# A change to a kernel

A Trainium2 kernel in raw Bass. Each change is traced through the code before it is run; then its result is given, and at the end why.

## The inputs

The reference program's inputs, by name, type and shape:

~~~text
L0_attn_hidden_states: float32 [16, 256, 128]
L0_attn_in_proj_w: float32 [128, 512]
L0_attn_conv_w: float32 [256, 4]
L0_attn_conv_b: float32 [256]
L0_attn_x_proj_w: float32 [256, 96]
L0_attn_dt_proj_w: float32 [64, 256]
L0_attn_dt_proj_b: float32 [256]
L0_attn_dt_ln_w: float32 [64]
L0_attn_b_ln_w: float32 [16]
L0_attn_c_ln_w: float32 [16]
L0_attn_A_log: float32 [256, 16]
L0_attn_D_skip: float32 [256]
L0_attn_out_proj_w: float32 [256, 128]
L0_attn_input_ln_w: float32 [128]
L0_attn_pre_moe_ln_w: float32 [128]
L0_attn_gate_w: float32 [128, 512]
L0_attn_up_w: float32 [128, 512]
L0_attn_down_w: float32 [512, 128]
L0_ffn_w1s: float32 [128, 512]
L0_ffn_w2s: float32 [128, 512]
L0_ffn_w3s: float32 [512, 128]
L0_ffn_W1: float32 [8, 128, 512]
L0_ffn_W2: float32 [8, 128, 512]
L0_ffn_W3: float32 [8, 512, 128]
L0_ffn_Wg: float32 [128, 8]
L0_c: float32 [16, 128]
L0_wmod: float32 [128, 768]
~~~

## The kernel

This version passes the check below. Parts that the changes do not touch are left out, as marked.

~~~python
from contextlib import ExitStack
import numpy as np
import concourse.bass as bass
from concourse import mybir
F32 = mybir.dt.float32
BF16 = mybir.dt.bfloat16
U32 = mybir.dt.uint32
I32 = mybir.dt.int32
ALU = mybir.AluOpType
ACT = mybir.ActivationFunctionType
AX = mybir.AxisListType.X
P = 128
B, S, D = 16, 256, 128
DI, NS, R, K = 256, 16, 64, 4
FF = 512
NE = 8
GB = 2
G = B // GB
GT = GB * S
TG = GT // P
NT = B * S // P
H = DI // P
FC = FF // P
XP = R + 2 * NS
BC = 2 * NS
REG = B * S + P
SPARE = NE * REG
TILES = NT + NE
EPS_LN, EPS_RMS = 1e-5, 1e-6
RING_A, RING_X, RING_H, RING_C, RING_P = 4, 2, 2, 2, 2
POOL_N = (1, 3, 5, 7, 9, 11, 13, 15)
WEIGHTS = 16 * 21
POOL_SETUP, DVE_SETUP = 25, 18
GATE_ROWS = 9
A_LINKS, C_LINKS = 12, 16
def positive(eng, sem, value):
    if not (isinstance(value, int) and value <= 0):
        eng.wait_ge(sem, value)
def build(nc, io, out):
    ctx = ExitStack()
    with ctx:
        def sb(name, shape, dt=F32):
            return ctx.enter_context(nc.sbuf_tensor(name, shape, dt))
        names = (
# ... lines 45 to 47 left out
            "a0_full", "a1_full", "c0_full", "c1_full",
            "a_dve", "a_act", "a_mv", "a_rstd", "a_xn", "a_h", "a_sq", "a_ln", "a_rms", "a_hn", "a_xpad", "a_conv",
            "a_zs", "a_silu", "a_proj_copy", "a_proj_ms", "a_proj_rs", "a_dtn", "a_parts", "a_dtnt", "bc_parts",
            "a_relu", "a_soft", "dt_ready", "u_ready",
            "b_full", "c_full", "c_copied", "da_ready", "bx_done", "h_done", "hc_dve", "hc_pool", "nsum_done",
            "c_dve", "c_act", "y_read", "yg_ready", "hid_ready", "c_sq", "c_ln", "c_rms", "c_hn", "c_silu", "c_prod",
            "c_sum", "c_scaled", "x2_ready", "c_mv", "c_rstd", "c_n2", "c_h2t", "c_h2tok", "c_eq", "c_onehot",
            "c_counts", "c_slot", "scattered", "c_gelu", "c_sprod", "c_gated", "base_ready",
# ... lines 56 to 59 left out
        s = {n: ctx.enter_context(nc.semaphore(n)) for n in names}
# ... lines 61 to 76 left out
        neg_a = sb("neg_a", [P, H, NS])
        conv_w, conv_b = sb("conv_w", [P, H, K]), sb("conv_b", [P, H])
# ... lines 79 to 85 left out
        SHARED = 2 * NE * FF
# ... lines 87 to 96 left out
        PAD = K - 1 + S
        xpad = part(H * GB * PAD).rearrange("p (h b t) -> p h b t", h=H, b=GB)
        conv = part(H * GT).rearrange("p (h b t) -> p h b t", h=H, b=GB)
# ... lines 100 to 112 left out
        NKEEP = 2 * H * GT
# ... lines 114 to 118 left out
        da = sb("da", [P, RING_A, H, GB, S])
# ... lines 120 to 156 left out
        bank = [ctx.enter_context(nc.psum_tensor(f"bank{i}", [P, 512], F32)) for i in range(8)]
        BB, BCC, Y, AW, CW = bank[0], bank[1], bank[2:4], bank[4:6], bank[6:8]
        xs_rows = nc.dram_tensor("xs_rows", (SPARE + P, D), F32, kind="Internal").ap()
        ys_rows = nc.dram_tensor("ys_rows", (TILES * P, D), F32, kind="Internal").ap()
        A_FREED = [("a_h", 1, 1), ("a_ln", 1, 1), ("a_xpad", 2, 1), ("a_xpad", 2, 2), ("a_zs", 2, 1), ("a_zs", 2, 2),
                   ("a_proj_copy", 1, 1), ("a_dtnt", 1, 1), ("bc_parts", 1, 1), ("a_relu", 2, 1), ("a_relu", 2, 2)]
        C_FREED = [("hid_ready", 1, 1), ("c_ln", 1, 1), ("c_silu", 4, 1), ("c_silu", 4, 2), ("c_prod", 4, 1),
# ... lines 164 to 174 left out
        def filled(eng, chain, uses, i, j):
            in_group = (len(uses) + 1 - i % 2) // 2
            eng.wait_ge(s[f"{chain}{i % 2}_full"], j * in_group + i // 2 + 1)
        A_XNT, A_SSQ, A_X, A_Z, A_PROJ, A_DTT, A_BCT, A_DT = 0, 1, 2, 4, 6, 7, 8, 9
# ... lines 179 to 188 left out
        def apart(eng):
            eng.wait_ge(s["pool_setup"], POOL_SETUP)
        def hc_of(g, n):
# ... lines 192 to 194 left out
            return s["hc_dve"], g * len(dve_n) + dve_n.index(n) + 1
        def back(g, n, k):
            g, n = (g, n - k) if n >= k else (g - 1, n - k + NS)
            return None if isinstance(g, int) and g < 0 else (g, n)
        def wait_hc(eng, step):
            if step is not None:
                eng.wait_ge(*hc_of(*step))
        def groups(eng, body):
            body(0, 0, True, False)
            with eng.Fori(0, (G - 2) // 2) as i:
                body(2 * i + 1, 1, True, True)
                body(2 * i + 2, 0, True, True)
            body(G - 1, (G - 1) % 2, False, True)
# ... lines 208 to 210 left out
            def load(dst, src, sem):
                sp.dma_start(dst, src).then_inc(s[sem], 16)
# ... lines 213 to 272 left out
        def _(pool):
# ... lines 274 to 307 left out
            def scan(g, q, n):
                if n not in POOL_N:
                    return
                pool.wait_ge(s["c_copied"], g * NS + n + 1)
                pool.wait_ge(s["h_done"], g * NS + n + 1)
                positive(pool, s["nsum_done"], g * NS + n - RING_P + 1)
                pool.tensor_tensor(hc[:, n % RING_P], hs[:, n % RING_H],
                                   cs[:, n % RING_C].unsqueeze(1).broadcast_to([P, H, GT]), ALU.mult)\
                    .then_inc(s["hc_pool"], 1)
            def c_scatter(j):
                apart(pool)
                pool.wait_ge(s["c_slot"], j + 1)
                pool.wait_ge(s["c_h2tok"], j + 1)
                for t in range(TG):
                    pool.indirect_dma_start(out=xs_rows, out_offset=bass.IndirectOffsetOnAxis(ap=slot[:, t:t + 1], axis=0),
                                            in_=h2_tok[:, t, :], in_offset=None).then_inc(s["scattered"], 16)
            def body(g, q, has_a, has_c):
                for n in range(NS):
                    scan(g, q, n)
                    if has_c and n == 14:
                        c_scatter(g - 1)
            groups(pool, body)
            c_scatter(G - 1)
            pool.wait_ge(s["tail_idx"], 1)
            for e in range(NE):
                pool.indirect_dma_start(out=xs_rows, out_offset=bass.IndirectOffsetOnAxis(ap=tail[:, e:e + 1], axis=0),
                                        in_=zeros[:, :], in_offset=None).then_inc(s["tails_out"], 16)
            def store(i, r):
                pool.wait_ge(s["yo"], 2 * i + r + 1)
# ... lines 337 to 344 left out
            for t in range(NT):
                pool.indirect_dma_start(out=y_rows[:, t, :], out_offset=None, in_=ys_rows,
                                        in_offset=bass.IndirectOffsetOnAxis(ap=gidx[:, t:t + 1], axis=0))\
                    .then_inc(s[f"gathered{t // TG}"], 16)
        @block.tensor
        def _(pe):
# ... lines 351 to 369 left out
            def a_take(i, j):
                take(pe, A_FREED, i, j)
                return AW[i % 2]
            def c_take(i, j):
                take(pe, C_FREED, i, j)
                return CW[i % 2]
            def a_xnt(j):
                pe.wait_ge(s["a_xn"], j + 1)
                w = a_take(A_XNT, j)
                for t in range(TG):
                    last = pe.transpose(w[:, t * P:(t + 1) * P], xn[:, t, :], ident[:, :])
                last.then_inc(s["a0_full"], 1)
            def a_ssq(j):
                pe.wait_ge(s["a_sq"], j + 1)
                mm(a_take(A_SSQ, j)[:, :], ones[:, :], sq_a, start=True, stop=True).then_inc(s["a1_full"], 1)
            def a_in(j, first):
                pe.wait_ge(s["a_hn"], j + 1)
                for h in range(2):
                    c = h if first == A_X else 2 + h
                    mm(a_take(first + h, j)[:, :], w_in[:, c * P:(c + 1) * P], hn, start=True, stop=True)\
                        .then_inc(s[f"a{h}_full"], 1)
            def a_proj(j, q):
                pe.wait_ge(s["a_silu"], j + 1)
                w = a_take(A_PROJ, j)
                for t in range(TG):
                    for h in range(H):
                        last = mm(w[:, t * XP:(t + 1) * XP], xs_[:, q, h, t * P:(t + 1) * P], w_xp[:, h, :],
                                  start=(h == 0), stop=(h == H - 1))
                last.then_inc(s["a0_full"], 1)
            def a_dtbc_t(j):
                apart(pe)
                pe.wait_ge(s["a_dtn"], j + 1)
                w = a_take(A_DTT, j)
                for t in range(TG):
                    last = pe.transpose(w[0:R, t * P:(t + 1) * P], dtn[:, t, :], ident[:, :])
                last.then_inc(s["a1_full"], 1)
                pe.wait_ge(s["a_parts"], j + 1)
                wb = a_take(A_BCT, j)[:, :].bitcast(BF16)
                for t in range(TG):
                    last = pe.transpose(wb[0:3 * BC, t * P:(t + 1) * P], parts_tok[:, t, :], identb[:, :])
                last.then_inc(s["a0_full"], 1)
            def a_dt(j):
                pe.wait_ge(s["a_dtnt"], j + 1)
                for h in range(H):
                    mm(a_take(A_DT + h, j)[:, :], w_dt[:, h * P:(h + 1) * P], dtn_t[0:R, :], start=True, stop=True)\
                        .then_inc(s[f"a{(A_DT + h) % 2}_full"], 1)
            def run_a(n, j, q):
                if n == 3:
                    a_xnt(j)
                    a_ssq(j)
                if n == 5:
                    a_in(j, A_X)
                    a_in(j, A_Z)
                if n == 8:
                    a_proj(j, q)
                if n == 11:
                    a_dtbc_t(j)
                if n == 12:
                    a_dt(j)
            def c_out(j):
                pe.wait_ge(s["yg_ready"], j + 1)
                w = c_take(C_OUT, j)
                for h in range(H):
                    last = mm(w[:, :], w_out[:, h, :], yt[:, h, :], start=(h == 0), stop=(h == H - 1))
                last.then_inc(s["c0_full"], 1)
            def c_ssq(j):
                pe.wait_ge(s["c_sq"], j + 1)
                mm(c_take(C_SSQ, j)[:, :], ones[:, :], tmp_c[:, :], start=True, stop=True).then_inc(s["c1_full"], 1)
            def c_pair(j, use, w, f, rhs):
                for k in range(2):
                    mm(c_take(use + k, j)[:, :], w[:, (f + k) * P:(f + k + 1) * P], rhs, start=True, stop=True)\
                        .then_inc(s[f"c{(use + k) % 2}_full"], 1)
            def c_down(j):
                pe.wait_ge(s["c_prod"], j * FC + FC)
                w = c_take(C_DOWN, j)
                for f in range(FC):
                    last = mm(w[:, :], w_down[:, f, :], prod_c[:, f, :], start=(f == 0), stop=(f == FC - 1))
                last.then_inc(s["c0_full"], 1)
            def c_ogt(j):
                pe.wait_ge(s["c_scaled"], j + 1)
                w = c_take(C_OGT, j)
                for t in range(TG):
                    last = pe.transpose(w[:, t * P:(t + 1) * P], act_c[:, 0, t * P:(t + 1) * P], ident[:, :])
                last.then_inc(s["c1_full"], 1)
            def c_n2t(j):
                pe.wait_ge(s["c_n2"], j + 1)
                w = c_take(C_N2T, j)
                for t in range(TG):
                    last = pe.transpose(w[:, t * P:(t + 1) * P], n2[:, t, :], ident[:, :])
                last.then_inc(s["c0_full"], 1)
            def c_back_logit(j):
                pe.wait_ge(s["c_h2t"], j + 1)
                w = c_take(C_BACK, j)
                for t in range(TG):
                    last = pe.transpose(w[:, t * P:(t + 1) * P], h2_t[:, t * P:(t + 1) * P], ident[:, :])
                last.then_inc(s["c1_full"], 1)
                w = c_take(C_LOGIT, j)
                for t in range(TG):
                    last = mm(w[:, t * NE:(t + 1) * NE], h2_t[:, t * P:(t + 1) * P], w_route[:, :], start=True, stop=True)
                last.then_inc(s["c0_full"], 1)
            def c_rank(j):
                pe.wait_ge(s["c_onehot"], j + 1)
                w = c_take(C_RANK, j)
                oh = onehot[:, :, :].rearrange("p t e -> p (t e)")
                mm(w[:, 0:TG * NE], tri[:, :], oh, start=True, stop=True)
                mm(w[:, TG * NE:2 * TG * NE], onesb[:, :], oh, start=True, stop=True).then_inc(s["c1_full"], 1)
            def c_shared(j):
                pe.wait_ge(s["c_sprod"], j * FC + FC)
                w = c_take(C_SHARED, j)
                for t in range(TG):
                    for f in range(FC):
                        last = mm(w[:, t * D:(t + 1) * D], prod_c[:, f, t * P:(t + 1) * P], w3s[:, f, :],
                                  start=(f == 0), stop=(f == FC - 1))
                last.then_inc(s["c0_full"], 1)
            def run_c(n, j):
                if n == 2:
                    c_out(j)
                if n == 3:
                    c_ssq(j)
                if n == 5:
                    pe.wait_ge(s["c_hn"], j + 1)
                    c_pair(j, C_G01, w_gate, 0, tmp_c[:, :])
                if n == 6:
                    c_pair(j, C_U01, w_up, 0, tmp_c[:, :])
                    c_pair(j, C_G23, w_gate, 2, tmp_c[:, :])
                if n == 7:
                    c_pair(j, C_U23, w_up, 2, tmp_c[:, :])
                if n == 8:
                    c_down(j)
                if n == 9:
                    c_ogt(j)
                if n == 10:
                    c_n2t(j)
                if n == 11:
                    c_back_logit(j)
                    c_pair(j, C_V01, w1s, 0, h2_t[:, :])
                if n == 12:
                    c_pair(j, C_W01, w2s, 0, h2_t[:, :])
                    c_pair(j, C_V23, w1s, 2, h2_t[:, :])
                if n == 13:
                    c_pair(j, C_W23, w2s, 2, h2_t[:, :])
                    c_rank(j)
                if n == 14:
                    c_shared(j)
            def sum_state(g, n):
                wait_hc(pe, (g, n))
                if n == 0:
                    positive(pe, s["y_read"], g)
                for h in range(H):
                    last = mm(Y[h][:, :], ident[:, :], hc[:, n % RING_P, h, :], start=(n == 0), stop=(n == NS - 1))
                last.then_inc(s["nsum_done"], 1)
            def rows(g, q, n):
                if n == 0:
                    pe.wait_ge(s["bc_parts"], g + 1)
                positive(pe, s["bx_done"], g * NS + n)
                mm(BB[:, :], sel[:, n:n + 1].broadcast_to([3 * BC, P]), parts_t[:, q, :], start=True, stop=True)\
                    .then_inc(s["b_full"], 1)
                positive(pe, s["c_copied"], g * NS + n)
                mm(BCC[:, :], sel[:, NS + n:NS + n + 1].broadcast_to([3 * BC, P]), parts_t[:, q, :],
                   start=True, stop=True).then_inc(s["c_full"], 1)
            def body(g, q, has_a, has_c):
                for n in range(NS):
                    if n + 1 < NS:
                        rows(g, q, n + 1)
                    elif has_a:
                        rows(g + 1, 1 - q, 0)
                    step = back(g, n, 2)
                    if step is not None:
                        sum_state(*step)
                    if has_a:
                        run_a(n, g + 1, 1 - q)
                    if has_c:
                        run_c(n, g - 1)
            for n in range(NS):
                run_a(n, 0, 0)
            rows(0, 0, 0)
            groups(pe, body)
            sum_state(G - 1, NS - 2)
            sum_state(G - 1, NS - 1)
            for n in range(NS):
                run_c(n, G - 1)
            XT_B, PT_B, DOWN_B = bank[0], bank[1], bank[2]
            UP1, UP2 = bank[3:5], bank[5:7]
            def e_transpose(i, r):
                pe.wait_ge(s[f"xt_in{r}"], 16 * i + 16)
                positive(pe, s["ext"], 2 * i + r)
                pe.transpose(XT_B[:, 0:P], xt[:, r, :], ident[:, :]).then_inc(s["xt_read"], 1)
            def e_up(i, r, w, banks, done, freed, e):
                positive(pe, s[freed], 2 * i + r - 1)
                mm(banks[r][:, :], ext[:, r, :], w[:, bass.ds(e, 1), :].rearrange("p o f -> p (o f)"),
                   start=True, stop=True).then_inc(s[done], 1)
            def e_prod_t(i, r):
                pe.wait_ge(s["prod_done"], 2 * i + r + 1)
                positive(pe, s["prodt"], 2 * i + r)
                for f in range(FC):
                    last = pe.transpose(PT_B[:, f * P:(f + 1) * P], pe_[:, r, f * P:(f + 1) * P], ident[:, :])
# ... lines 566 to 590 left out
            e_transpose(0, 0)
            e_step(0, 0, (0, 1), None)
            with pe.Fori(0, TILES // 2 - 1) as i:
                e_step(i, 1, (i + 1, 0), (i, 0))
                e_step(i + 1, 0, (i + 1, 1), (i, 1))
            L = TILES // 2 - 1
            e_step(L, 1, None, (L, 0))
            e_prod_t(L, 1)
            e_down(L, 1, expert_of(L, 1))
        @block.scalar
        def _(act):
            f = act.activation
            act.wait_ge(s["cond_in"], 32)
            f(c_silu[:, :], c_sb[:, :], ACT.Silu).then_inc(s["silu_c"], 1)
            act.wait_ge(s["silu_ct_ps"], 1)
            f(c_t[:, :], Y[0][:, 0:B], ACT.Copy).then_inc(s["silu_ct"], 1)
            act.wait_ge(s["weights_in"], WEIGHTS)
            f(neg_a[:, :, :], neg_a[:, :, :], ACT.Exp).then_inc(s["exp_a"], 1)
            act.wait_ge(s["pool_setup"], POOL_SETUP)
            act.wait_ge(s["dve_setup"], DVE_SETUP)
            link_a = chained(act, "a_act", 3)
            link_c = chained(act, "c_act", 1)
            def a_rstd(j):
                act.wait_ge(s["a_mv"], j + 1)
                link_a(j, f(rstd_a[:, :], mv_a[:, 1, :], ACT.Ln, scale=1.0 / D, bias=eps_ln[:, :]))
                f(rstd_a[:, :], rstd_a[:, :], ACT.Exp, scale=-0.5).then_inc(s["a_rstd"], 1)
            def a_h(j, q):
                filled(act, "a", A_FREED, A_XNT, j)
                positive(act, s["hid_ready"], j - 1)
                for b in range(GB):
                    last = f(h_t[:, q, b * S:(b + 1) * S], AW[0][:, b * S:(b + 1) * S], ACT.Identity,
                             scale=a_mod[:, 1, b:b + 1], bias=a_mod[:, 0, b:b + 1])
                last.then_inc(s["a_h"], 1)
                act.wait_ge(s["a_h"], j + 1)
                f(sq_a, h_t[:, q, :], ACT.Square).then_inc(s["a_sq"], 1)
            def a_rms(j):
                filled(act, "a", A_FREED, A_SSQ, j)
                positive(act, s["a_hn"], j)
                f(rms_a, AW[1][:, :], ACT.Ln, scale=1.0 / D, bias=eps_rms[:, :]).then_inc(s["a_ln"], 1)
                act.wait_ge(s["a_ln"], j + 1)
                f(rms_a, rms_a, ACT.Exp, scale=-0.5).then_inc(s["a_rms"], 1)
            def a_xcopy(j):
                positive(act, s["a_conv"], j)
                for h in range(H):
                    filled(act, "a", A_FREED, A_X + h, j)
                    f(xpad[:, h, :, K - 1:PAD], AW[h][:, :].rearrange("p (b t) -> p b t", b=GB), ACT.Copy)\
                        .then_inc(s["a_xpad"], 1)
            def a_silu(j, q):
                positive(act, s["yg_ready"], j - 1)
                for h in range(H):
                    filled(act, "a", A_FREED, A_Z + h, j)
                    f(zs[:, q, h, :], AW[h][:, :], ACT.Silu).then_inc(s["a_zs"], 1)
                act.wait_ge(s["a_conv"], j + 1)
                f(xs_[:, q, :, :].rearrange("p h t -> p (h t)"), conv.rearrange("p h b t -> p (h b t)"), ACT.Silu)\
                    .then_inc(s["a_silu"], 1)
            def a_proj_copy(j):
                filled(act, "a", A_FREED, A_PROJ, j)
                w = AW[0][:, 0:TG * XP].rearrange("p (t c) -> p t c", t=TG)
                f(proj_sq, w, ACT.Square)
                f(proj, w, ACT.Copy).then_inc(s["a_proj_copy"], 1)
            def a_proj_rs(j):
                act.wait_ge(s["a_proj_ms"], j + 1)
                f(proj_rs[:, 0, :], proj_ms[:, 0, :], ACT.Ln, scale=1.0 / R, bias=eps_rms[:, :])
                link_a(j, f(proj_rs[:, 1:3, :], proj_ms[:, 1:3, :], ACT.Ln, scale=1.0 / NS, bias=eps_rms[:, :]))
                f(proj_rs[:, :, :], proj_rs[:, :, :], ACT.Exp, scale=-0.5).then_inc(s["a_proj_rs"], 1)
            def a_transposed(j, q):
                filled(act, "a", A_FREED, A_DTT, j)
                f(dtn_t[0:R, :], AW[1][0:R, :], ACT.Copy, scale=1.0).then_inc(s["a_dtnt"], 1)
                filled(act, "a", A_FREED, A_BCT, j)
                f(parts_t[:, q, :], AW[0][:, :].bitcast(BF16)[0:3 * BC, 0:GT], ACT.Copy).then_inc(s["bc_parts"], 1)
            def a_soft(j):
                positive(act, s["dt_ready"], j)
                for h in range(H):
                    filled(act, "a", A_FREED, A_DT + h, j)
                    w = AW[(A_DT + h) % 2]
                    last = f(soft[:, h, :], w[:, :], ACT.Abs, bias=dt_b[:, h:h + 1])
                    f(relu[:, h, :], w[:, :], ACT.Relu, bias=dt_b[:, h:h + 1]).then_inc(s["a_relu"], 1)
                act.wait_ge(s["a_relu"], H * (j + 1))
                link_a(j, f(soft, soft, ACT.Exp, scale=-1.0))
                f(soft, soft, ACT.Ln, bias=one[:, :]).then_inc(s["a_soft"], 1)
            def run_a(n, j, q):
                if n == 1:
                    a_rstd(j)
                if n == 3:
                    a_h(j, q)
                if n == 4:
                    a_rms(j)
                if n == 5:
                    a_xcopy(j)
                if n == 7:
                    a_silu(j, q)
                if n == 8:
                    a_proj_copy(j)
                if n == 9:
                    a_proj_rs(j)
                if n == 11:
                    a_transposed(j, q)
                if n == 12:
                    a_soft(j)
            def c_sq_rms(j):
                act.wait_ge(s["hid_ready"], j + 1)
                f(tmp_c[:, :], hid[:, :], ACT.Square).then_inc(s["c_sq"], 1)
                filled(act, "c", C_FREED, C_SSQ, j)
                f(rms_c[:, :], CW[1][:, :], ACT.Ln, scale=1.0 / D, bias=eps_rms[:, :]).then_inc(s["c_ln"], 1)
                act.wait_ge(s["c_ln"], j + 1)
                f(rms_c[:, :], rms_c[:, :], ACT.Exp, scale=-0.5).then_inc(s["c_rms"], 1)
            def c_act(j, use, chunk, func, done, read):
                for k in range(2):
                    filled(act, "c", C_FREED, use + k, j)
                    if chunk:
                        act.wait_ge(s[read], j * FC + chunk + k - 1)
                    f(act_c[:, k, :], CW[(use + k) % 2][:, :], func).then_inc(s[done], 1)
            def c_scale(j):
                act.wait_ge(s["c_sum"], j + 1)
                for b in range(GB):
                    last = f(act_c[:, 0, b * S:(b + 1) * S], act_c[:, 1, b * S:(b + 1) * S], ACT.Copy, scale=c_mod[:, 2, b:b + 1])
                last.then_inc(s["c_scaled"], 1)
            def c_rstd(j):
                act.wait_ge(s["c_mv"], j + 1)
                link_c(j, f(rstd_c[:, :], mv_c[:, 1, :], ACT.Ln, scale=1.0 / D, bias=eps_ln[:, :]))
                f(rstd_c[:, :], rstd_c[:, :], ACT.Exp, scale=-0.5).then_inc(s["c_rstd"], 1)
            def c_h2t(j):
                filled(act, "c", C_FREED, C_N2T, j)
                for b in range(GB):
                    last = f(h2_t[:, b * S:(b + 1) * S], CW[0][:, b * S:(b + 1) * S], ACT.Identity,
                             scale=c_mod[:, 4, b:b + 1], bias=c_mod[:, 3, b:b + 1])
                last.then_inc(s["c_h2t"], 1)
            def c_h2tok(j):
                filled(act, "c", C_FREED, C_BACK, j)
                positive(act, s["scattered"], 16 * TG * j)
                f(h2_tok[:, :, :].rearrange("p t d -> p (t d)"), CW[1][:, :], ACT.Copy).then_inc(s["c_h2tok"], 1)
            def run_c(n, j):
                if n == 3:
                    c_sq_rms(j)
                if n == 5:
                    c_act(j, C_G01, 0, ACT.Silu, "c_silu", "c_prod")
                if n == 7:
                    c_act(j, C_G23, 2, ACT.Silu, "c_silu", "c_prod")
                if n == 8:
                    c_scale(j)
                if n == 9:
                    c_rstd(j)
                if n == 10:
                    c_h2t(j)
                if n == 11:
                    c_h2tok(j)
                if n == 12:
                    c_act(j, C_V01, 0, ACT.Gelu, "c_gelu", "c_sprod")
                if n == 13:
                    c_act(j, C_V23, 2, ACT.Gelu, "c_gelu", "c_sprod")
            def body(g, q, has_a, has_c):
                for n in range(NS):
                    if n == 0:
                        act.wait_ge(s["dt_ready"], g + 1)
                    positive(act, s["h_done"], g * NS + n - RING_A + 1)
                    for h in range(H):
                        last = f(da[:, n % RING_A, h, :, 1:S], dt[:, q, h, :].rearrange("p (b t) -> p b t", b=GB)[:, :, 1:S],
                                 ACT.Exp, scale=neg_a[:, h, n:n + 1])
                    last.then_inc(s["da_ready"], 1)
                    act.wait_ge(s["c_full"], g * NS + n + 1)
                    wait_hc(act, back(g, n, RING_C))
                    f(cs[:, n % RING_C, :], BCC[:, :], ACT.Copy).then_inc(s["c_copied"], 1)
                    if has_c and n == 7:
                        run_c(n, g - 1)
                    if has_a:
                        run_a(n, g + 1, 1 - q)
                    if has_c and n != 7:
                        run_c(n, g - 1)
            for n in range(NS):
                run_a(n, 0, 0)
            groups(act, body)
            for n in range(NS):
                run_c(n, G - 1)
            def e_ext(i, r):
                act.wait_ge(s["xt_read"], 2 * i + r + 1)
                positive(act, s["up2_ps"], 2 * i + r - 1)
                f(ext[:, r, :], bank[0][:, 0:P], ACT.Copy).then_inc(s["ext"], 1)
            def e_gelu(i, r):
                act.wait_ge(s["up1_ps"], 2 * i + r + 1)
                positive(act, s["prod_done"], 2 * i + r - 1)
                f(gel[:, r, :], bank[3 + r][:, :], ACT.Gelu).then_inc(s["gelu_done"], 1)
            e_ext(0, 0)
# ... lines 773 to 781 left out
        def _(dve):
# ... lines 783 to 821 left out
            def a_stats(j):
                if isinstance(j, int) and j == 0:
                    dve.wait_ge(s["x_first_in"], 16)
                else:
                    dve.wait_ge(s["x_rest_in"], 16 * (G - 1))
                    dve.wait_ge(s["a_h"], j)
                dve.tensor_copy(a_mod[:, :, :], mods[:, 0:2, bass.ds(GB * j, GB)])
                for t in range(TG):
                    last = dve.bn_stats(stats_a[:, t, :], x_all[:, bass.ds(j * TG + t, 1), :].rearrange("p o d -> p (o d)"))
                link_a(j, last)
                aggregate(j, stats_a, mv_a, link_a, "a_mv")
            def a_norm(j):
                dve.wait_ge(s["a_rstd"], j + 1)
                dve.wait_ge(s["a_mv"], j + 1)
                for t in range(TG):
                    last = dve.tensor_scalar(xn[:, t, :], x_all[:, bass.ds(j * TG + t, 1), :].rearrange("p o d -> p (o d)"),
                                             mv_a[:, 0, t:t + 1], rstd_a[:, t:t + 1], ALU.subtract, ALU.mult)
                last.then_inc(s["a_xn"], 1)
            def a_hn(j, q):
                dve.wait_ge(s["a_rms"], j + 1)
                dve.scalar_tensor_tensor(hn, h_t[:, q, :], ln_in[:, :], rms_a, ALU.mult, ALU.mult).then_inc(s["a_hn"], 1)
            def a_conv(j):
                positive(dve, s["a_silu"], j)
                for h in range(H):
                    dve.wait_ge(s["a_xpad"], H * j + h + 1)
                    last = dve.tensor_scalar(conv[:, h], xpad[:, h, :, K - 1:PAD], conv_w[:, h, K - 1:K], conv_b[:, h:h + 1],
                                             ALU.mult, ALU.add)
                link_a(j, last)
                for k in range(K - 1):
                    for h in range(H):
                        last = dve.scalar_tensor_tensor(conv[:, h], xpad[:, h, :, k:k + S], conv_w[:, h, k:k + 1], conv[:, h],
                                                        ALU.mult, ALU.add)
                    if k < K - 2:
                        link_a(j, last)
                last.then_inc(s["a_conv"], 1)
            def a_ms(j):
                dve.wait_ge(s["a_proj_copy"], j + 1)
                dve.tensor_reduce(proj_ms[:, 0, :], proj_sq[:, :, 0:R], AX, ALU.add)
                dve.tensor_reduce(proj_ms[:, 1:3, :].rearrange("p s t -> p t s"),
                                  proj_sq[:, :, R:XP].rearrange("p t (s n) -> p t s n", s=2), AX, ALU.add)\
                    .then_inc(s["a_proj_ms"], 1)
            def a_parts(j):
                dve.wait_ge(s["a_proj_rs"], j + 1)
                dve.tensor_tensor(dtn, proj[:, :, 0:R], proj_rs[:, 0, :].unsqueeze(2).broadcast_to([P, TG, R]), ALU.mult)\
                    .then_inc(s["a_dtn"], 1)
                b4 = bcn.rearrange("p t (s n) -> p t s n", s=2)
                link_a(j, dve.tensor_tensor(b4, proj[:, :, R:XP].rearrange("p t (s n) -> p t s n", s=2),
                                            proj_rs[:, 1:3, :].rearrange("p s t -> p t s").unsqueeze(3)
                                            .broadcast_to([P, TG, 2, NS]), ALU.mult))
                link_a(j, dve.tensor_tensor(bcn, bcn, ln_bc[:, :].unsqueeze(1).broadcast_to([P, TG, BC]), ALU.mult))
                for k in range(2):
                    piece = parts_tok[:, :, k * BC:(k + 1) * BC]
                    link_a(j, dve.tensor_copy(piece, bcn))
                    link_a(j, dve.tensor_tensor(bcn, bcn, piece, ALU.subtract))
                dve.tensor_copy(parts_tok[:, :, 2 * BC:3 * BC], bcn).then_inc(s["a_parts"], 1)
            def a_u(j, q):
                dve.wait_ge(s["a_soft"], j + 1)
                dve.tensor_tensor(dt[:, q], soft, relu, ALU.add).then_inc(s["dt_ready"], 1)
                dve.wait_ge(s["dt_ready"], j + 1)
                dve.tensor_tensor(u[:, q], dt[:, q], xs_[:, q], ALU.mult).then_inc(s["u_ready"], 1)
            def run_a(n, j, q):
                if n == 0:
                    a_stats(j)
                if n == 2:
                    a_norm(j)
                if n == 4:
                    a_hn(j, q)
                if n == 6:
                    a_conv(j)
                if n == 9:
                    a_ms(j)
                if n == 10:
                    a_parts(j)
                if n == 14:
                    a_u(j, q)
            def c_y(j, q):
                dve.wait_ge(s["nsum_done"], (j + 1) * NS)
                dve.tensor_copy(c_mod[:, :, :], mods[:, :, bass.ds(GB * j, GB)])
                for h in range(H):
                    last = dve.scalar_tensor_tensor(yt[:, h, :], xs_[:, q, h, :], d_skip[:, h:h + 1], Y[h][:, :], ALU.mult, ALU.add)
                last.then_inc(s["y_read"], 1)
                dve.wait_ge(s["y_read"], j + 1)
                dve.tensor_tensor(yt, yt, zs[:, q], ALU.mult).then_inc(s["yg_ready"], 1)
            def c_hid(j, q):
                filled(dve, "c", C_FREED, C_OUT, j)
                dve.tensor_tensor(hid[:, :], CW[0][:, :], h_t[:, q, :], ALU.add).then_inc(s["hid_ready"], 1)
            def c_hn(j):
                dve.wait_ge(s["c_rms"], j + 1)
                dve.scalar_tensor_tensor(tmp_c[:, :], hid[:, :], ln_moe[:, :], rms_c[:, :], ALU.mult, ALU.mult)\
                    .then_inc(s["c_hn"], 1)
            def c_product(j, use, chunk, acted, done):
                for k in range(2):
                    dve.wait_ge(s[acted], j * FC + chunk + k + 1)
                    filled(dve, "c", C_FREED, use + k, j)
                    dve.tensor_tensor(prod_c[:, chunk + k, :], act_c[:, k, :], CW[(use + k) % 2][:, :], ALU.mult)\
                        .then_inc(s[done], 1)
            def c_sum(j):
                filled(dve, "c", C_FREED, C_DOWN, j)
                dve.tensor_tensor(act_c[:, 1, :], CW[0][:, :], hid[:, :], ALU.add).then_inc(s["c_sum"], 1)
            def group_of(j):
                return x_all[:, bass.ds(j * TG, TG), :]
            def c_x2(j):
                filled(dve, "c", C_FREED, C_OGT, j)
                dve.tensor_tensor(group_of(j), CW[1][:, :].rearrange("p (t d) -> p t d", t=TG), group_of(j), ALU.add)\
                    .then_inc(s["x2_ready"], 1)
                apart(dve)
                dve.wait_ge(s["x2_ready"], j + 1)
                for t in range(TG):
                    last = dve.bn_stats(stats_c[:, t, :], x_all[:, bass.ds(j * TG + t, 1), :].rearrange("p o d -> p (o d)"))
                link_c(j, last)
                aggregate(j, stats_c, mv_c, link_c, "c_mv")
            def c_n2(j):
                dve.wait_ge(s["c_rstd"], j + 1)
                dve.wait_ge(s["c_mv"], j + 1)
                for t in range(TG):
                    last = dve.tensor_scalar(n2[:, t, :], x_all[:, bass.ds(j * TG + t, 1), :].rearrange("p o d -> p (o d)"),
                                             mv_c[:, 0, t:t + 1], rstd_c[:, t:t + 1], ALU.subtract, ALU.mult)
                last.then_inc(s["c_n2"], 1)
            def over_e(a):
                return a.unsqueeze(2).broadcast_to([P, TG, NE])
            def c_onehot(j):
                filled(dve, "c", C_FREED, C_LOGIT, j)
                lg = CW[0][:, 0:TG * NE].rearrange("p (t e) -> p t e", t=TG)
                link_c(j, dve.tensor_reduce(lmax[:, :], lg, AX, ALU.max))
                dve.tensor_tensor(eq[:, :, :], lg, over_e(lmax[:, :]), ALU.is_equal).then_inc(s["c_eq"], 1)
                dve.wait_ge(s["c_eq"], j + 1)
                link_c(j, dve.tensor_tensor(eq[:, :, :], eq[:, :, :], rev[:, :].unsqueeze(1).broadcast_to([P, TG, NE]), ALU.mult))
                link_c(j, dve.tensor_reduce(emax[:, :], eq[:, :, :], AX, ALU.max))
                dve.tensor_tensor(onehot[:, :, :], eq[:, :, :], over_e(emax[:, :]), ALU.is_equal).then_inc(s["c_onehot"], 1)
                dve.wait_ge(s["c_onehot"], j + 1)
                link_c(j, dve.tensor_copy(onehot_all[:, bass.ds(j * TG, TG), :], onehot[:, :, :]))
            def c_slots(j):
# ... lines 954 to 964 left out
                link_c(j, dve.tensor_tensor(slot_f[:, :], slot_f[:, :], rank[:, :], ALU.add))
                positive(dve, s["scattered"], 16 * TG * j)
                dve.tensor_copy(slot[:, :], slot_f[:, :]).then_inc(s["c_slot"], 1)
            def c_base(j):
                filled(dve, "c", C_FREED, C_SHARED, j)
                g4 = gate_b[:, bass.ds(GB * j, GB), :].unsqueeze(2).broadcast_to([P, GB, TG // GB, D])
                dve.tensor_tensor(rms_c[:, :].rearrange("p (b t d) -> p b t d", b=GB, d=D),
                                  CW[0][:, :].rearrange("p (b t d) -> p b t d", b=GB, d=D), g4, ALU.mult).then_inc(s["c_gated"], 1)
                dve.wait_ge(s["c_gated"], j + 1)
                dve.tensor_tensor(group_of(j), rms_c[:, :].rearrange("p (t d) -> p t d", t=TG), group_of(j), ALU.add)\
                    .then_inc(s["base_ready"], 1)
            def run_c(n, j, q):
                if n == 1:
                    c_y(j, q)
                if n == 2:
                    c_hid(j, q)
                if n == 4:
                    c_hn(j)
                if n == 6:
                    c_product(j, C_U01, 0, "c_silu", "c_prod")
                if n == 7:
                    c_product(j, C_U23, 2, "c_silu", "c_prod")
                if n == 8:
                    c_sum(j)
                if n == 9:
                    c_x2(j)
                if n == 10:
                    c_n2(j)
                if n == 11:
                    c_onehot(j)
                if n == 12:
                    c_product(j, C_W01, 0, "c_gelu", "c_sprod")
                if n == 13:
                    c_product(j, C_W23, 2, "c_gelu", "c_sprod")
                if n == 14:
                    c_slots(j)
                if n == 15:
                    c_base(j)
            def scan_input(g, q, n):
                if n == 0:
                    dve.wait_ge(s["u_ready"], g + 1)
                dve.wait_ge(s["b_full"], g * NS + n + 1)
                positive(dve, s["h_done"], g * NS + n - RING_X + 1)
                dve.tensor_tensor(bx[:, n % RING_X], u[:, q], BB[:, :].unsqueeze(1).broadcast_to([P, H, GT]), ALU.mult)\
                    .then_inc(s["bx_done"], 1)
            def product(g, n):
                if n in POOL_N:
                    return
                dve.wait_ge(s["c_copied"], g * NS + n + 1)
                dve.wait_ge(s["h_done"], g * NS + n + 1)
                positive(dve, s["nsum_done"], g * NS + n - RING_P + 1)
                dve.tensor_tensor(hc[:, n % RING_P], hs[:, n % RING_H],
                                  cs[:, n % RING_C].unsqueeze(1).broadcast_to([P, H, GT]), ALU.mult)\
                    .then_inc(s["hc_dve"], 1)
            def body(g, q, has_a, has_c):
                for n in range(NS):
                    if n + 1 < NS:
                        scan_input(g, q, n + 1)
                    elif has_a:
                        scan_input(g + 1, 1 - q, 0)
                    dve.wait_ge(s["bx_done"], g * NS + n + 1)
                    dve.wait_ge(s["da_ready"], g * NS + n + 1)
                    wait_hc(dve, back(g, n, RING_H))
                    dve.tensor_tensor_scan(hs[:, n % RING_H].rearrange("p h t -> p (h t)"),
                                           da[:, n % RING_A].rearrange("p h b t -> p (h b t)"),
                                           bx[:, n % RING_X].rearrange("p h t -> p (h t)"), 0.0, ALU.mult, ALU.add)\
                        .then_inc(s["h_done"], 1)
                    step = back(g, n, 1)
                    if step is not None:
                        product(*step)
                    if has_a:
                        run_a(n, g + 1, 1 - q)
                    if has_c:
                        run_c(n, g - 1, 1 - q)
# ... lines 1039 to 1094 left out
            L = TILES // 2 - 1
# ... lines 1096 to 1108 left out
_INS = ["L0_attn_hidden_states", "L0_attn_in_proj_w", "L0_attn_conv_w", "L0_attn_conv_b", "L0_attn_x_proj_w",
# ... lines 1110 to 1113 left out
_BY_HALF = ("L0_attn_conv_b", "L0_attn_dt_proj_b", "L0_attn_D_skip")
def kernel(**inputs):
# ... lines 1116 to 1121 left out
    for name in _INS:
# ... lines 1123 to 1127 left out
        io[name] = nc.dram_tensor(f"in_{name}", a.shape, _mybir.dt.from_np(a.dtype), kind="ExternalInput").ap()
    out = nc.dram_tensor("out_0", (B, S, D), _mybir.dt.float32, kind="ExternalOutput").ap()
# ... lines 1130 to 1133 left out
~~~

## The check

Each version is built for the chip and then run in the instruction-level simulator with its race detector on. The run must end, and the outputs must be finite and agree with the reference within bounds. A version can fail by a data race, a semaphore race, a deadlock, NaN or inf, wrong values, a read of memory that it has not written, or a refusal by the build. The simulator fills memory that was never written with NaN and refuses most reads of bytes that still belong to an earlier tile.

## Change 1, to the kernel above

~~~diff
--- before.py
+++ after.py
@@ -28,11 +28,13 @@
 TILES = NT + NE
 EPS_LN, EPS_RMS = 1e-5, 1e-6
 RING_A, RING_X, RING_H, RING_C, RING_P = 4, 2, 2, 2, 2
-POOL_N = (1, 3, 5, 7, 9, 11, 13, 15)
+POOL_N = (0, 2, 4, 6, 8, 10, 12, 14)
 WEIGHTS = 16 * 21
 POOL_SETUP, DVE_SETUP = 25, 18
 GATE_ROWS = 9
 A_LINKS, C_LINKS = 12, 16
+TABLE_STEPS = (6, 13)
+EXP_LN = "natural_log_exp_and_others"
 def positive(eng, sem, value):
     if not (isinstance(value, int) and value <= 0):
         eng.wait_ge(sem, value)
@@ -324,7 +326,7 @@
             def body(g, q, has_a, has_c):
                 for n in range(NS):
                     scan(g, q, n)
-                    if has_c and n == 14:
+                    if has_c and n == 15:
                         c_scatter(g - 1)
             groups(pool, body)
             c_scatter(G - 1)
@@ -414,17 +416,18 @@
                     mm(a_take(A_DT + h, j)[:, :], w_dt[:, h * P:(h + 1) * P], dtn_t[0:R, :], start=True, stop=True)\
                         .then_inc(s[f"a{(A_DT + h) % 2}_full"], 1)
             def run_a(n, j, q):
+                if n == 2:
+                    a_xnt(j)
                 if n == 3:
-                    a_xnt(j)
                     a_ssq(j)
                 if n == 5:
                     a_in(j, A_X)
                     a_in(j, A_Z)
                 if n == 8:
                     a_proj(j, q)
+                if n == 10:
+                    a_dtbc_t(j)
                 if n == 11:
-                    a_dtbc_t(j)
-                if n == 12:
                     a_dt(j)
             def c_out(j):
                 pe.wait_ge(s["yg_ready"], j + 1)
@@ -491,25 +494,24 @@
                     c_pair(j, C_G01, w_gate, 0, tmp_c[:, :])
                 if n == 6:
                     c_pair(j, C_U01, w_up, 0, tmp_c[:, :])
+                if n == 7:
                     c_pair(j, C_G23, w_gate, 2, tmp_c[:, :])
-                if n == 7:
                     c_pair(j, C_U23, w_up, 2, tmp_c[:, :])
-                if n == 8:
+                if n == 9:
                     c_down(j)
-                if n == 9:
+                if n == 10:
                     c_ogt(j)
-                if n == 10:
+                if n == 12:
                     c_n2t(j)
-                if n == 11:
                     c_back_logit(j)
+                if n == 13:
                     c_pair(j, C_V01, w1s, 0, h2_t[:, :])
-                if n == 12:
                     c_pair(j, C_W01, w2s, 0, h2_t[:, :])
+                if n == 14:
                     c_pair(j, C_V23, w1s, 2, h2_t[:, :])
-                if n == 13:
                     c_pair(j, C_W23, w2s, 2, h2_t[:, :])
+                if n == 15:
                     c_rank(j)
-                if n == 14:
                     c_shared(j)
             def sum_state(g, n):
                 wait_hc(pe, (g, n))
@@ -533,13 +535,14 @@
                         rows(g, q, n + 1)
                     elif has_a:
                         rows(g + 1, 1 - q, 0)
-                    step = back(g, n, 2)
-                    if step is not None:
-                        sum_state(*step)
+                    for k in {0: (2, 1), 1: ()}.get(n, (2,)):
+                        step = back(g, n, k)
+                        if step is not None:
+                            sum_state(*step)
+                    if has_c:
+                        run_c(n, g - 1)
                     if has_a:
                         run_a(n, g + 1, 1 - q)
-                    if has_c:
-                        run_c(n, g - 1)
             for n in range(NS):
                 run_a(n, 0, 0)
             rows(0, 0, 0)
@@ -605,6 +608,7 @@
             act.wait_ge(s["silu_ct_ps"], 1)
             f(c_t[:, :], Y[0][:, 0:B], ACT.Copy).then_inc(s["silu_ct"], 1)
             act.wait_ge(s["weights_in"], WEIGHTS)
+            act.preload_act_table_set(EXP_LN)
             f(neg_a[:, :, :], neg_a[:, :, :], ACT.Exp).then_inc(s["exp_a"], 1)
             act.wait_ge(s["pool_setup"], POOL_SETUP)
             act.wait_ge(s["dve_setup"], DVE_SETUP)
@@ -635,11 +639,12 @@
                     filled(act, "a", A_FREED, A_X + h, j)
                     f(xpad[:, h, :, K - 1:PAD], AW[h][:, :].rearrange("p (b t) -> p b t", b=GB), ACT.Copy)\
                         .then_inc(s["a_xpad"], 1)
-            def a_silu(j, q):
+            def a_silu_z(j, q):
                 positive(act, s["yg_ready"], j - 1)
                 for h in range(H):
                     filled(act, "a", A_FREED, A_Z + h, j)
                     f(zs[:, q, h, :], AW[h][:, :], ACT.Silu).then_inc(s["a_zs"], 1)
+            def a_silu_x(j, q):
                 act.wait_ge(s["a_conv"], j + 1)
                 f(xs_[:, q, :, :].rearrange("p h t -> p (h t)"), conv.rearrange("p h b t -> p (h b t)"), ACT.Silu)\
                     .then_inc(s["a_silu"], 1)
@@ -677,19 +682,22 @@
                     a_rms(j)
                 if n == 5:
                     a_xcopy(j)
+                if n == 6:
+                    a_silu_z(j, q)
                 if n == 7:
-                    a_silu(j, q)
+                    a_silu_x(j, q)
                 if n == 8:
                     a_proj_copy(j)
                 if n == 9:
                     a_proj_rs(j)
+                if n == 10:
+                    a_transposed(j, q)
                 if n == 11:
-                    a_transposed(j, q)
-                if n == 12:
                     a_soft(j)
-            def c_sq_rms(j):
+            def c_square(j):
                 act.wait_ge(s["hid_ready"], j + 1)
                 f(tmp_c[:, :], hid[:, :], ACT.Square).then_inc(s["c_sq"], 1)
+            def c_rms(j):
                 filled(act, "c", C_FREED, C_SSQ, j)
                 f(rms_c[:, :], CW[1][:, :], ACT.Ln, scale=1.0 / D, bias=eps_rms[:, :]).then_inc(s["c_ln"], 1)
                 act.wait_ge(s["c_ln"], j + 1)
@@ -721,45 +729,66 @@
                 f(h2_tok[:, :, :].rearrange("p t d -> p (t d)"), CW[1][:, :], ACT.Copy).then_inc(s["c_h2tok"], 1)
             def run_c(n, j):
                 if n == 3:
-                    c_sq_rms(j)
-                if n == 5:
+                    c_rms(j)
+                if n == 6:
                     c_act(j, C_G01, 0, ACT.Silu, "c_silu", "c_prod")
                 if n == 7:
                     c_act(j, C_G23, 2, ACT.Silu, "c_silu", "c_prod")
-                if n == 8:
+                if n == 10:
                     c_scale(j)
-                if n == 9:
+                if n == 11:
                     c_rstd(j)
-                if n == 10:
+                if n == 12:
                     c_h2t(j)
-                if n == 11:
                     c_h2tok(j)
-                if n == 12:
+                if n == 13:
                     c_act(j, C_V01, 0, ACT.Gelu, "c_gelu", "c_sprod")
-                if n == 13:
+                if n == 14:
                     c_act(j, C_V23, 2, ACT.Gelu, "c_gelu", "c_sprod")
+            def decay(g, q, n):
+                if n == 0:
+                    act.wait_ge(s["dt_ready"], g + 1)
+                positive(act, s["h_done"], g * NS + n - RING_A + 1)
+                for h in range(H):
+                    last = f(da[:, n % RING_A, h, :, 1:S], dt[:, q, h, :].rearrange("p (b t) -> p b t", b=GB)[:, :, 1:S],
+                             ACT.Exp, scale=neg_a[:, h, n:n + 1])
+                last.then_inc(s["da_ready"], 1)
+            def decays(g, q, n, has_a):
+                if n in TABLE_STEPS:
+                    ahead = (1, 2)
+                elif n - 1 in TABLE_STEPS:
+                    ahead = ()
+                else:
+                    ahead = (1,)
+                for k in ahead:
+                    if n + k < NS:
+                        decay(g, q, n + k)
+                    elif has_a:
+                        decay(g + 1, 1 - q, n + k - NS)
             def body(g, q, has_a, has_c):
                 for n in range(NS):
-                    if n == 0:
-                        act.wait_ge(s["dt_ready"], g + 1)
-                    positive(act, s["h_done"], g * NS + n - RING_A + 1)
-                    for h in range(H):
-                        last = f(da[:, n % RING_A, h, :, 1:S], dt[:, q, h, :].rearrange("p (b t) -> p b t", b=GB)[:, :, 1:S],
-                                 ACT.Exp, scale=neg_a[:, h, n:n + 1])
-                    last.then_inc(s["da_ready"], 1)
+                    decays(g, q, n, has_a)
                     act.wait_ge(s["c_full"], g * NS + n + 1)
                     wait_hc(act, back(g, n, RING_C))
                     f(cs[:, n % RING_C, :], BCC[:, :], ACT.Copy).then_inc(s["c_copied"], 1)
-                    if has_c and n == 7:
+                    if has_c and n == 3:
+                        c_square(g - 1)
+                    if has_a and n == 3:
+                        run_a(n, g + 1, 1 - q)
+                    if has_c:
                         run_c(n, g - 1)
-                    if has_a:
+                    if has_a and n != 3:
                         run_a(n, g + 1, 1 - q)
-                    if has_c and n != 7:
-                        run_c(n, g - 1)
+                    if n - 1 in TABLE_STEPS:
+                        act.preload_act_table_set(EXP_LN)
             for n in range(NS):
                 run_a(n, 0, 0)
+            act.preload_act_table_set(EXP_LN)
+            decay(0, 0, 0)
             groups(act, body)
             for n in range(NS):
+                if n == 3:
+                    c_square(G - 1)
                 run_c(n, G - 1)
             def e_ext(i, r):
                 act.wait_ge(s["xt_read"], 2 * i + r + 1)
@@ -840,20 +869,22 @@
             def a_hn(j, q):
                 dve.wait_ge(s["a_rms"], j + 1)
                 dve.scalar_tensor_tensor(hn, h_t[:, q, :], ln_in[:, :], rms_a, ALU.mult, ALU.mult).then_inc(s["a_hn"], 1)
-            def a_conv(j):
-                positive(dve, s["a_silu"], j)
-                for h in range(H):
-                    dve.wait_ge(s["a_xpad"], H * j + h + 1)
-                    last = dve.tensor_scalar(conv[:, h], xpad[:, h, :, K - 1:PAD], conv_w[:, h, K - 1:K], conv_b[:, h:h + 1],
-                                             ALU.mult, ALU.add)
-                link_a(j, last)
-                for k in range(K - 1):
-                    for h in range(H):
-                        last = dve.scalar_tensor_tensor(conv[:, h], xpad[:, h, :, k:k + S], conv_w[:, h, k:k + 1], conv[:, h],
-                                                        ALU.mult, ALU.add)
-                    if k < K - 2:
+            def a_conv(j, taps):
+                for k in taps:
+                    if k == 0:
+                        positive(dve, s["a_silu"], j)
+                        for h in range(H):
+                            dve.wait_ge(s["a_xpad"], H * j + h + 1)
+                            last = dve.tensor_scalar(conv[:, h], xpad[:, h, :, K - 1:PAD], conv_w[:, h, K - 1:K],
+                                                     conv_b[:, h:h + 1], ALU.mult, ALU.add)
+                    else:
+                        for h in range(H):
+                            last = dve.scalar_tensor_tensor(conv[:, h], xpad[:, h, :, k - 1:k - 1 + S],
+                                                            conv_w[:, h, k - 1:k], conv[:, h], ALU.mult, ALU.add)
+                    if k < K - 1:
                         link_a(j, last)
-                last.then_inc(s["a_conv"], 1)
+                    else:
+                        last.then_inc(s["a_conv"], 1)
             def a_ms(j):
                 dve.wait_ge(s["a_proj_copy"], j + 1)
                 dve.tensor_reduce(proj_ms[:, 0, :], proj_sq[:, :, 0:R], AX, ALU.add)
@@ -882,17 +913,19 @@
             def run_a(n, j, q):
                 if n == 0:
                     a_stats(j)
-                if n == 2:
+                if n == 1:
                     a_norm(j)
                 if n == 4:
                     a_hn(j, q)
+                if n == 5:
+                    a_conv(j, (0, 1))
                 if n == 6:
-                    a_conv(j)
+                    a_conv(j, (2, 3))
+                if n == 8:
+                    a_ms(j)
                 if n == 9:
-                    a_ms(j)
-                if n == 10:
                     a_parts(j)
-                if n == 14:
+                if n == 12:
                     a_u(j, q)
             def c_y(j, q):
                 dve.wait_ge(s["nsum_done"], (j + 1) * NS)
@@ -982,23 +1015,22 @@
                     c_hn(j)
                 if n == 6:
                     c_product(j, C_U01, 0, "c_silu", "c_prod")
-                if n == 7:
+                if n == 8:
                     c_product(j, C_U23, 2, "c_silu", "c_prod")
-                if n == 8:
+                if n == 9:
                     c_sum(j)
-                if n == 9:
+                if n == 10:
                     c_x2(j)
-                if n == 10:
+                if n == 11:
                     c_n2(j)
-                if n == 11:
+                if n == 12:
                     c_onehot(j)
-                if n == 12:
+                if n == 13:
                     c_product(j, C_W01, 0, "c_gelu", "c_sprod")
-                if n == 13:
+                if n == 14:
                     c_product(j, C_W23, 2, "c_gelu", "c_sprod")
-                if n == 14:
+                if n == 15:
                     c_slots(j)
-                if n == 15:
                     c_base(j)
             def scan_input(g, q, n):
                 if n == 0:
~~~

### Trace

1. Hunks in order.
 - Constants: `POOL_N` odd to even; new `TABLE_STEPS = (6, 13)` and `EXP_LN`.
 - Pool: `c_scatter(g - 1)` moves from n=14 to 15.
 - PE: `a_xnt` at 2, `a_dtbc_t` 10, `a_dt` 11; C uses in banks 6 and 7 move one or two steps later; the state sums at n=0 become two and at n=1 none; `run_c` now comes before `run_a`.
 - ACT: table preloads; `a_silu` and `c_sq_rms` split; `da` produced one or two steps ahead.
 - DVE: `a_conv` split over steps 5 and 6; `a_norm` 1, `a_ms` 8, `a_parts` 9, `a_u` 12; C steps shifted.

2. `POOL_N` even. `product` returns for even n and Pool's `scan` handles them, so each n has one producer. The printed line of `hc_of` counts by `dve_n.index(n)`; its Pool line and the definition of `dve_n` are left out. With 8 steps each, both counts stay 8 per group. Step (G-1, 15) now belongs to DVE: the body does `product` one step late, so a call after `groups` is needed. That tail is left out (1039 to 1094), and whether it already calls `product(G - 1, NS - 1)` cannot be read. PE's last `sum_state(G - 1, NS - 1)` depends on it. It is noted as a risk, not a finding.

3. State sums. At n=0 of g=1 PE sums (0,14) and (0,15), at n=1 nothing, at n=2 (1,0). Order 14, 15, 0 is complete, and the two last sums still follow `groups`. For g=0 `back` gives None at n=0, and n=1 has an empty tuple. Can (0,15) block PE at n=0? DVE at its step 0 first needs `b_full` 18, which PE issued in `rows(g, q, n + 1)` before the sums; that one needs `c_copied` 17, from ACT at step 0, which waits for Pool's product 14, which waits `nsum_done` 13, from PE at step 14. Then DVE scans 0 and does product 15, with `nsum_done` 14 already met at PE step 15. No cycle. `c_y` at DVE step 1 waits for 16 sums, all issued at PE step 0; sum (1,0) waits `y_read` 1 at PE step 2, which `c_y` gives.

4. Rings with even Pool. Pool (g,0) writes `hc` slot 0 after `nsum_done` 16g-1, hence after sum 14 read it. Pool (g,2) needs 16g+1, sum (g,0), at PE step 2. DVE's scan 4 waits for product 2, which that releases. ACT overwrites `cs` slot n%2 after `wait_hc(act, back(g, n, RING_C))`. Each slot keeps its release.

5. `decays`. Prologue makes n=0; steps 0..5 make 1..6; step 6 makes 7 and 8; step 7 none; 8..12 make 9..13; 13 makes 14 and 15; 14 none; 15 makes 0 of g+1. Each is made once and in order, so `da_ready` counts hold. Slot check: n=8 overwrites the slot of 4 and waits `h_done` 16g+5, which counts scan 4. n=15 waits 16g+12, which counts scan 11. At ACT step 13 DVE reaches scan 11 without any later ACT step. At step 15 the next group waits `dt_ready` g+2, set by `a_u` at DVE step 12, which needs `a_soft` at ACT step 11. With has_a false the `elif` skips it. Column 0 of `da` is still not written here; setup is left out and its columns are untouched by the change.

6. Does `a_u` at 12 overwrite `dt[:, 1-q]` too early? Its last readers are the decays of g-1, and DVE already waited for all their `da_ready` counts. `u[:, 1-q]` was last read by DVE's own `bx` products, whose `bx_done` counts DVE waited on.

7. Splitting `a_silu`: the wait `positive(act, s["yg_ready"], j - 1)` sits in `a_silu_z` at step 6, before `a_silu_x` at 7 on the same engine. It protects both `zs` and `xs_` from `c_y(j-2)`. It still covers both writes.

8. Splitting `c_sq_rms`, at step 3. ACT: `c_square`, `a_h` with its Square, then `c_rms`. PE: `c_ssq` waits `c_sq`; `a_ssq` waits `a_sq`; ACT's `c_rms` then waits for `c1_full`. ACT has issued both squares before it blocks, and `a_h` needs only `a_xnt` from PE step 2. The hid_ready wait now precedes in `c_square`, so `rms_c` is still written after `c_base` of the earlier group. In the tail `c_square(G - 1)` precedes `run_c(3)`.

9. C chain, steps 5 to 9. PE 5 writes G01; ACT 6 applies Silu; PE 6 U01 takes the banks on `c_silu`; DVE 6 multiplies. PE 7 G23 takes them on `c_prod`; ACT 7 also waits `c_prod` for `act_c`; PE 7 U23 takes on G23's `c_silu`; DVE 8 multiplies; PE 9 sums down. Can PE 7 starve ACT 7? ACT's `c_full` for n=7 came at PE 6, and `rows(8)` waits for `c_copied` of 7, issued before ACT's `run_c`. DVE 7 has no chain work. No loop arises.

10. Steps 9 to 12. DVE 9 `c_sum`, ACT 10 `c_scale`, PE 10 `c_ogt`, DVE 10 `c_x2`, ACT 11 `c_rstd`, DVE 11 `c_n2`, PE 12 `c_n2t`, ACT 12 `c_h2t`, PE 12 back and logits, DVE 12 `c_onehot`. `c_back_logit` blocks PE on ACT 12, whose only PE need, N2T, was already issued. Logits reuse bank 6 after `c_h2t`. Each link points to an equal or earlier step with the producer first.

11. Steps 13 to 15. V01 takes banks freed by `c_h2tok` and `c_eq`; W01 by `c_gelu` at ACT 13; V23 by `c_sprod` at DVE 13; W23 by `c_gelu` at ACT 14; rank and shared by `c_sprod` at DVE 14. DVE 15 takes rank, then shared. The use order on PE is unchanged, so `filled` and `take` count as before (`take` and `c_slots` partly left out). `c_scatter` at Pool 15 waits for `c_slot` of DVE 15; before that DVE's `scattered` wait counts only earlier scatters.

12. A chain. PE 2 `a_xnt` follows `a_xn` of DVE 1, which follows ACT 1 and DVE 0. Conv: DVE 5 waits for ACT 5's copies, filled by PE 5. PE's Z matmuls wait on those same copies, and ACT 5 needs only X. PE 8, ACT 8, DVE 8, ACT 9, DVE 9, PE 10, ACT 10, PE 11, ACT 11, DVE 12 form a forward chain. At PE 10 `c_ogt` comes first and waits for ACT 10's `c_scale`, which ACT does before `a_transposed`.

13. `a_conv` numbers: k=0 bias and tap 3; k=1,2,3 use slices 0,1,2 with matching weights. Links at k=0,1,2 are three, as before, so `A_LINKS` 12 holds; the last increments `a_conv`. `chained` is left out, but the link order is unchanged.

14. Preloads: the Trainium skill names `natural_log_exp_and_others` as holding exp and ln, with cheap functions as filler in every set. After steps 7 and 14 no Silu or Gelu remains before the next Exp, and every other function is still loaded before use by the compiler's pass. The call touches no buffer or semaphore; its signature is not printed.

15. Weighing: no wait was lost and no cycle appears. The riskiest new access is `da` written two steps ahead, closed by `positive(act, s["h_done"], g * NS + n - RING_A + 1)`. The remaining doubt is the unseen DVE tail for step 15, which would hang if it lacked the product. The forecast is a pass.

Verdict before the run: it passes the check (chance of passing: 84 in 100).

### Result

The version passed the check.

## Why change 1 passed

A near version deadlocked:

~~~text
DeadlockException: Deadlock detected!
simulate(): machine quiescent with 10 timeline(s) still parked — deadlock:
  Core 0: ACT waits for DVE, DVE waits for PE, PE waits for ACT.
  The program has branches, so an instruction said to be still to come may never run.
  Core 0: ACT is stuck at I-2454 (Activation, kernel.py:624): hid_ready (Sem158) is 0 and must be >= 1. DVE I-3726 (TensorTensor, kernel.py:932) would add 1, but comes 8 instructions after I-3709, where DVE is stuck; 3 more instructions would add to it.
[cut]
~~~

From that version to this one (the hunks that bear on the fault; 6 others are left out):

~~~diff
--- before.py
+++ after.py
@@ -419,8 +419,8 @@
                 if n == 2:
                     a_xnt(j)
+                if n == 3:
                     a_ssq(j)
-                if n == 4:
+                if n == 5:
                     a_in(j, A_X)
-                if n == 5:
                     a_in(j, A_Z)
                 if n == 8:
@@ -486,7 +486,7 @@
                 last.then_inc(s["c0_full"], 1)
             def run_c(n, j):
+                if n == 2:
+                    c_out(j)
                 if n == 3:
-                    c_out(j)
-                if n == 4:
                     c_ssq(j)
                 if n == 5:
@@ -536,11 +536,12 @@
                     elif has_a:
                         rows(g + 1, 1 - q, 0)
-                    step = back(g, n, 2)
-                    if step is not None:
-                        sum_state(*step)
+                    for k in {0: (2, 1), 1: ()}.get(n, (2,)):
+                        step = back(g, n, k)
+                        if step is not None:
+                            sum_state(*step)
+                    if has_c:
+                        run_c(n, g - 1)
                     if has_a:
                         run_a(n, g + 1, 1 - q)
-                    if has_c:
-                        run_c(n, g - 1)
             for n in range(NS):
                 run_a(n, 0, 0)
@@ -676,9 +677,9 @@
                 if n == 1:
                     a_rstd(j)
-                if n == 2:
+                if n == 3:
                     a_h(j, q)
-                if n == 3:
+                if n == 4:
                     a_rms(j)
-                if n == 4:
+                if n == 5:
                     a_xcopy(j)
                 if n == 6:
@@ -1000,7 +1008,7 @@
                     .then_inc(s["base_ready"], 1)
             def run_c(n, j, q):
+                if n == 1:
+                    c_y(j, q)
                 if n == 2:
-                    c_y(j, q)
-                if n == 3:
                     c_hid(j, q)
                 if n == 4:
~~~

The riskiest place is step 3, where ACT's `a_h` holds `positive(act, s["hid_ready"], j - 1)`. With j = g+1 it needs `c_hid(g-1)` done. The wait protects `h_t[:, q]`, which `c_hid` reads.

The near version had `a_h` at ACT step 2, `a_ssq` at PE step 2, and `c_out` and `c_hid` at step 3. The message names ACT stuck on `hid_ready` at 0, needing 1, in a cycle ACT, DVE, PE. Counting lines from the hunk headers, the stuck Activation is the first `f(h_t[...])` of `a_h` (g=1, j=2). PE likely sat in `a_ssq` on `a_sq`, which `a_h` must first produce. DVE likely sat on `b_full` at step 3, behind that PE step; the message does not name those two waits.

Here `c_y` is at DVE step 1, `c_out` at PE step 2 and issued ahead of `a_xnt`, `c_hid` at DVE step 2, and `a_ssq` and `a_h` at step 3. So `hid_ready` is reached without `a_sq`. The first kernel had these five at the same steps.

The rule comes from the code: each engine's stream is in order, so a wait must not precede work that its producer needs. It was met on the simulator; a chip was not run.

The trace in hindsight. Steps 8 and 12, with the PE order in step 3, decided it, but the key wait was missed.

Step 8, "`a_h` needs only `a_xnt` from PE step 2": false; `a_h` also waits `hid_ready` at j-1, which is g. `c_square` waits for that same count just before, so the conclusion stands.

Step 3, "that one needs `c_copied` 17": the `b_full` 18 matmul waits `bx_done` 17; `c_copied` 17 gates the second matmul of `rows`.

Step 12, "ACT 5 needs only X": `a_xcopy` also waits `a_conv` at j, already met by the previous group.

Step 1, "C uses in banks 6 and 7 move one or two steps later": not all of them; `c_out`, `c_ssq`, G01, U01 and U23 stay at steps 2, 3, 5, 6 and 7.

Step 10, "whose only PE need, N2T": ACT 12 also waits `c_full` for n=12, issued at PE 11, and its `c_h2tok` waits for BACK. Of ACT 12's work, PE's `c_back_logit` waits only for `c_h2t`, which comes before `c_h2tok`, so the conclusion stands.

Steps 2 and 11 rested on left-out lines (the DVE tail, `c_slots`), steps 9 to 11 on partly printed `C_FREED`, and step 14 on an unprinted signature. The pass settles step 2's tail doubt and the preload's acceptance in the simulator.

To carry over. When steps of interleaved in-order engine streams are moved, list every wait inside each moved function, buffer-reuse waits such as `hid_ready` in `a_h` included, and check that its producer's chain needs nothing queued behind a consumer of the waiting function.
